# A change to a kernel

A Trainium2 kernel in raw Bass. Each change is traced through the code before it is run; then its result is given, and at the end why.

## The inputs

The reference program's inputs, by name, type and shape:

~~~text
L0_attn_a_x: float32 [4, 512, 128]
L0_attn_a_W1: float32 [128, 256]
L0_attn_a_b1: float32 [256]
L0_attn_a_W2: float32 [128, 256]
L0_attn_a_b2: float32 [256]
L0_attn_a_conv_w: float32 [256, 4]
L0_attn_a_conv_b: float32 [256]
L0_attn_a_A_log: float32 [256, 16]
L0_attn_a_x_proj_w: float32 [256, 96]
L0_attn_a_dt_proj_w: float32 [64, 256]
L0_attn_a_dt_proj_b: float32 [256]
L0_attn_a_D_skip: float32 [256]
L0_attn_a_Wo: float32 [256, 128]
L0_attn_a_bo: float32 [128]
L0_attn_b_Wqkv: float32 [384, 128]
L0_attn_b_bqkv: float32 [384]
L0_attn_b_Wd: float32 [128, 128]
L0_attn_b_bd: float32 [128]
L0_ffn_ln1_g: float32 [128]
L0_ffn_ln1_b: float32 [128]
L0_ffn_ln2_g: float32 [128]
L0_ffn_ln2_b: float32 [128]
L0_ffn_wq: float32 [128, 128]
L0_ffn_bq: float32 [128]
L0_ffn_wk: float32 [128, 128]
L0_ffn_bk: float32 [128]
L0_ffn_wv: float32 [128, 128]
L0_ffn_bv: float32 [128]
L0_ffn_wo: float32 [128, 128]
L0_ffn_bo: float32 [128]
L0_ffn_gate_w: float32 [128, 8]
L0_ffn_gate_b: float32 [8]
L0_ffn_w1: float32 [8, 128, 512]
L0_ffn_b1: float32 [8, 512]
L0_ffn_w2: float32 [8, 512, 128]
L0_ffn_b2: float32 [8, 128]
~~~

## The kernel

This version passes the check below. Parts that the changes do not touch are left out, as marked.

~~~python
# ... lines 1 to 4 stand in the diff
F32 = mybir.dt.float32
U32 = mybir.dt.uint32
BF16 = mybir.dt.bfloat16
ALU = mybir.AluOpType
ACT = mybir.ActivationFunctionType
AX = mybir.AxisListType
P = 128
B, S, H = 4, 512, 128
T = B * S
TPB = S // P
# ... lines 15 to 18 left out
NH, HD = 16, 8
E, F = 8, 512
FT = F // P
SCALE = float(HD) ** -0.5
# ... lines 23 to 38 left out
def lay_out(inputs):
# ... lines 40 to 48 left out
    def by_quadrant(m):
        return m.reshape(GROUPS, GROUP, HD, H).transpose(1, 0, 2, 3).reshape(P, H)
    def rotary(fn, other):
        angle = np.tile(np.arange(S, dtype=np.float32), (P, 1))
        return np.where((np.arange(P) % HD < 2)[:, None], fn(angle), np.float32(other)).astype(np.float32)
# ... lines 54 to 63 left out
    arrays = {
# ... lines 65 to 90 left out
        "cos": rotary(np.cos, 1.0), "sin": rotary(np.sin, 0.0) * np.where(np.arange(P) % HD == 0, -1, 1)[:, None].astype(np.float32),
        "head_sum": np.kron(np.eye(NH), np.ones((HD, 1))).astype(np.float32),
# ... lines 93 to 142 left out
        def sb(name, shape, dt=F32):
            return ctx.enter_context(nc.sbuf_tensor("m_" + name, shape, dt))
        ps = ctx.enter_context(nc.psum_tensor("m_ps", [P, 8 * S], F32))
        def bank(k, n=1):
# ... lines 147 to 709 left out
        last = nc.vector.bn_stats(buf["stats"][:, t, :], src(t))
# ... lines 711 to 714 left out
        last = nc.vector.bn_aggr(buf["mv"][:, t, :], buf["stats"][:, t, :])
# ... lines 716 to 720 left out
        last = nc.vector.tensor_scalar(buf["out"][:, t, :], src(t), buf["mv"][:, t, 0:1], buf["rstd"][:, t:t + 1],
                                       ALU.subtract, ALU.mult)
# ... lines 723 to 728 left out
PARTS = 3
QK_ROWS = PARTS * PARTS * HD
# ... lines 731 to 733 left out
GROUP = P // HEAD_COLS
# ... lines 735 to 745 left out
def query_rows(scr):
    return scr.rearrange("i d h s -> (i d) h s").unsqueeze(1).to_broadcast([PARTS * HD, PARTS, scr.shape[2], S]).rearrange(
# ... lines 748 to 752 left out
def rows_of_part(i):
    return slice(i * PARTS * HD, (i + 1) * PARTS * HD)
UNITS = NH * TPB
LAG = 32
QUARTERS = 4
EARLY = ((B - 1) * S - (E - 1) * P) // P
# ... lines 759 to 767 left out
V_COLS = HD + 1
V_ROW = NH * V_COLS + HEAD_COLS - V_COLS + 1
def ffn_phase(core, nc, tag, stores=False):
# ... lines 771 to 773 left out
    with ExitStack() as ctx:
        def sb(name, shape, dt=F32):
            return ctx.enter_context(nc.sbuf_tensor(tag + name, shape, dt))
# ... lines 777 to 789 left out
        operands = sb("operands", [P, 2 * NH * S])
        ops = operands[:, :].bitcast(BF16).rearrange("p (o i h s) -> p o i h s", o=2, i=2, h=NH)
# ... lines 792 to 799 left out
        o_nat = sb("o_nat", [P, TPB, NH, HD])
# ... lines 801 to 809 left out
        first = sb("first", [P, TPB])
# ... lines 811 to 833 left out
        def reuse(n):
            late[0] += n
            return operands[:, late[0] - n:late[0]]
# ... lines 837 to 849 left out
        names = ("route_early rows_early_out owner_early_out scattered_first passed wall_in ones_in v_set ids_in n_stats n_mv n_var n_rstd xh_out xb_out hn_out hT_ps hT_sb qk_ps qk_sb "
                 "split v_ps v_sb parts_stored max_ps max_out m_split mT_ps m_out "
# ... lines 852 to 869 left out
        def v_of(b, t, hd):
            return v_op[:, b % 3, t, hd * V_COLS:hd * V_COLS + HEAD_COLS]
# ... lines 872 to 877 left out
        def due(i, places):
            return next(((b, k) for k, place in enumerate(places) for b in range(B) if b * UNITS + place == i), None)
# ... lines 880 to 925 left out
        with nc.Block() as block:
            @block.gpsimd
            def _(pool):
# ... lines 929 to 942 left out
                def split(b):
                    pool.wait_ge(s["qk_sb"], 2 * b)
                    pool.wait_ge(s["parts_stored"], 16 * 2 * PARTS * (b - 1))
# ... lines 946 to 1004 left out
            def _(sp):
                def store_parts(b):
                    for j in range(PARTS):
                        sp.wait_ge(s["split"], (b - 1) * SPLIT_OPS + 2 * j + 1)
                        for i, scr in enumerate((q_scr[b, j], k_scr[b, :, j])):
                            sp.dma_start(scr.rearrange("d h s -> h d s"), part[:, i, j, :]).then_inc(s["parts_stored"], 16)
                    sp.wait_ge(s["parts_stored"], 16 * 2 * PARTS * b)
# ... lines 1012 to 1026 left out
                def load_walls(first):
                    for e in range(first, first + E // 4):
# ... lines 1029 to 1034 left out
                for b in range(B):
                    shifts(b, 0)
                    shifts(b, 1)
                    if b + 1 < B:
                        store_parts(b + 1)
# ... lines 1040 to 1071 left out
            def _(act):
# ... lines 1073 to 1082 left out
                def values(b):
# ... lines 1084 to 1086 left out
                    nc.scalar.copy(v_heads(b)[:, :, :, 0:HD], ps[:, SIDE, :].rearrange(
                        "p (t h d) -> p t h d", t=TPB, d=HD)).then_inc(s["v_sb"], 1)
# ... lines 1089 to 1181 left out
            def _(dve):
# ... lines 1183 to 1198 left out
                def maximum(b, u):
# ... lines 1200 to 1219 left out
                def divisors(b, g):
                    dve.wait_ge(s["oT_ps"], b * GROUPS + g + 1)
                    nc.vector.reciprocal(z_inv[:, :, :], o_of()[:, :, :, HD]).then_inc(s["z_out"], 1)
                def divided(b, g):
# ... lines 1224 to 1226 left out
                    nc.vector.tensor_tensor(o_nat[:, :, g * GROUP:(g + 1) * GROUP, :], o_of()[:, :, :, 0:HD],
                                            z_inv[:, :, :].unsqueeze(3).to_broadcast([P, TPB, GROUP, HD]),
# ... lines 1229 to 1269 left out
                def picked(b):
                    dve.wait_ge(s["rank_out"], b + 1)
                    nc.vector.tensor_reduce(first[:, :], lg[:, :, :], AX.X, ALU.max).then_inc(s["pick_out"], 1)
                def hot(b):
                    dve.wait_ge(s["pick_out"], b + 1)
                    nc.vector.tensor_tensor(onehot_b[:, :, :], down_count, first[:, :].unsqueeze(2).to_broadcast([P, TPB, E]),
                                            ALU.is_equal).then_inc(s["hotb_out"], 1)
                    nc.vector.tensor_tensor(onehot[:, :, :], down_count, first[:, :].unsqueeze(2).to_broadcast([P, TPB, E]),
# ... lines 1278 to 1375 left out
                def stage(j):
                    own = dve.value_load(owner_early[0:1, j:j + 1] if j < EARLY else owner[0:1, j - EARLY:j - EARLY + 1],
# ... lines 1378 to 1382 left out
                    nc.vector.tensor_copy(staged[:, j % STAGES, :].unsqueeze(1), wall[:, bass.ds(own, 1), :]).then_inc(s["stage_out"], 1)
# ... lines 1384 to 1391 left out
                for i in range((B + 2) * UNITS):
                    m, mu = divmod(i, UNITS)
                    last, before_last, after = m - 1, m - 2, m + 1
                    if m < B:
                        maximum(m, mu)
# ... lines 1397 to 1461 left out
            def _(pe):
# ... lines 1463 to 1483 left out
                def for_maximum(b, u):
                    hd, t, n = u // TPB, u % TPB, b * UNITS + u
                    if u % (GROUP * TPB) == 0:
                        pe.wait_ge(op_in[b % 2][hd // GROUP], 16 * (1 + PARTS) * (b // 2 + 1))
                    if n >= MAX_BANKS:
                        pe.wait_ge(s["max_out"], n - MAX_BANKS + 1)
                    nc.tensor.matmul(ps[:, MAXQ[n % MAX_BANKS], :], q_op(b, QK)[:, hd, t * P:(t + 1) * P],
                                     k_op(b, QK)[:, hd, :], start=True, stop=True).then_inc(s["max_ps"], 1)
# ... lines 1492 to 1496 left out
                def score(b, u):
                    q, hh, n = u // GROUP, u % GROUP, b * UNITS + u
                    g, t = q // TPB, q % TPB
                    if u == 0:
                        pe.wait_ge(s["ones_in"], 32)
                    if u % IN_QUARTER == 0:
                        pe.wait_ge(m_in[u // IN_QUARTER], 16 * (b + 1))
                    if n >= SCORE_BANKS:
                        pe.wait_ge(s["e_out"], n - SCORE_BANKS + 1)
                    hd = g * GROUP + hh
                    nc.tensor.matmul(ps[:, SCORE[n % SCORE_BANKS], :], k_op(b, QKS)[:, hd, t * P:(t + 1) * P],
                                     q_op(b, QKS)[:, hd, :], start=True, stop=True).then_inc(s["s_ps"], 1)
# ... lines 1509 to 1576 left out
                for i in range((B + 2) * UNITS):
# ... lines 1578 to 1580 left out
                    if m < B:
                        for_maximum(m, mu)
                    if 0 <= b < B:
                        score(b, u)
# ... lines 1585 to 1650 left out
BLK = 16
BLKS = P // BLK
TURNS = BLKS - 1
PADDED = GROUPS * (GROUP * HEAD_COLS + HD)
TURNED = GROUPS * (HEAD_COLS + HD)
SPAN = 2 * BLK
# ... lines 1657 to 1662 left out
LEAD = 6
# ... lines 1664 to 1667 left out
def delta_phase(core, nc):
# ... lines 1669 to 1671 left out
    with ExitStack() as ctx:
        def sb(name, shape, dt=F32):
            return ctx.enter_context(nc.sbuf_tensor("d_" + name, shape, dt))
# ... lines 1675 to 1678 left out
        var_eps = sb("var", [P, TPB])
        rstd = sb("rstd", [P, TPB])
        qk = sb("qk", [P, 2, S])
        swap = sb("swap", [P, 2, S])
        rest = sb("rest", [P, 2, S])
        xh = swap[:, 0, :].rearrange("p (t h) -> p t h", t=TPB)
        hT = rest[:, 0, :]
        part = sb("part", [P, 2, PARTS, S], BF16)
# ... lines 1687 to 1693 stand in the diff
        min_rest = sb("min_rest", [P, NH])
        max_part = sb("max_part", [PARTS * NH, P], BF16)
        sii = sb("sii", [P, 2, TPB, NH])
        diff = sb("diff", [P, NH])
        eii = sb("eii", [P, 4, NH])
        e_nat = sb("e_nat", [P, 3, NH, P])
        e_off = [None] + [sb(f"e_off{t}", [P, NH, t, P]) for t in range(1, TPB)]
        z_col = sb("z_col", [P, 2, NH])
# ... lines 1702 to 1716 left out
        names = ("set zero_set pad_in ln_stats ln_mv ln_var ln_rstd ln_done swapped rot1 rot2 rot3 prod_out split_q split_k parts_stored "
                 "first_in0 first_in1 first_in2 op_in0 op_in1 bias_out m_split diff_out eii_out vn_out m_stored m_in_even m_in_odd sums_out z_out z_spread e_stored e_in "
                 "blk_step x_stored x_in g_ps gT_sb gn_ps gn_sb at_ps hop_in at_sb an_ps an_sb "
                 "act_ps act_out dve_ps dve_out").split()
        s = {n: core.sem("d_" + n) for n in names}
        TILES_N = B * TPB
# ... lines 1723 to 1738 left out
        def of_head(t, hd):
            return t[:, hd * HEAD_COLS:(hd + 1) * HEAD_COLS]
        def heads_of(half):
            return slice(half * NH // 2, (half + 1) * NH // 2)
        def own_cols(t):
            return t.rearrange("p (g c) -> p g c", g=GROUPS)[:, :, 0:P].rearrange(
                "p g (q c) -> p g q c", q=GROUP)[:, :, :, 0:HD]
# ... lines 1746 to 1757 left out
        def in_program(n):
            return 0 <= n < TILES_N
        def heads_at_once(n):
            return max(1, GROUP // (n % TPB + 1)) if n % TPB < 2 else 1
        def maxima_in(n, h):
            first, second = n + 3, n + 4
            if in_program(first) and first % TPB == 0:
                return [(first, g) for g in {3: (0,), 4: (1,), 5: (2, 3)}.get(h, ())] + (
                    [(second, g) for g in {6: (0, 1), 7: (2, 3), 8: (4, 5), 9: (6, 7)}.get(h, ())])
            if in_program(second) and second % TPB == 1:
                return [(second, g) for g in {6: (0, 1), 7: (2, 3), 8: (4, 5), 9: (6, 7)}.get(h, ())]
            if in_program(second) and second % TPB >= 2 and h <= 9:
                start = (0, 1, 2, 4, 6, 8, 10, 12, 14, 15, 16)
                return [(second, g) for g in range(start[h], start[h + 1])]
            return []
        def maxima_done(n, h):
            first, second = n + 3, n + 4
            if in_program(first) and first % TPB == 0 and h == 6:
                return first
            if in_program(second) and second % TPB == 1 and h == 10:
                return second
            if in_program(second) and second % TPB >= 2 and h == 10:
                return second
            return None
        def block_sums_in(n, h):
            first, second = n + 2, n + 3
            if second == 0:
                return [(0, 2 * (h - 11)), (0, 2 * (h - 11) + 1)] if h in (11, 12) else []
# ... lines 1786 to 1792 stand in the diff
        def scores_in(n, h):
            m = n + 3
            if not in_program(m):
                return []
            t = m % TPB
            if m == 0:
                return [2 * (h - 9), 2 * (h - 9) + 1] if h in (9, 10) else []
            if t == 0:
# ... lines 1801 to 1810 stand in the diff
            return (-2, 12) if m == 1 else (m - 2, 2)
        def spread_at(m):
            return {0: (-3, 13), 1: (-2, 13)}.get(m, (m - 2, 3))
        def own_sum_at(m):
            return {0: (-3, 13), 1: (-2, 12)}.get(m, (m - 2, 0 if m % TPB else 1))
        def inverted_at(m):
            return {0: (-2, 1), 1: (-1, 1)}.get(m, (m - 2, 4))
        def batch_at(place, n, h):
            return next((b for b in range(B) if place(b) == (n, h)), None)
        def tile_at(place, n, h):
            return next((m for m in (n + 2, n + 3) if in_program(m) and place(m) == (n, h)), None)
        def later_tile_at(place, n, h):
            m = tile_at(place, n, h)
# ... lines 1824 to 1833 stand in the diff
        def dve_use(kind, n, i=0):
            dve_place[kind, n, i] = len(dve_place)
        for n in range(-LEAD, TILES_N):
            if n >= 1:
                dve_use("output", n - 1)
            for h in range(HOOKS):
                if later_tile_at(turned_sums_at, n, h) is not None:
                    dve_use("turned_sums", later_tile_at(turned_sums_at, n, h))
                if starts_in(n, 4) is not None and h == 6:
                    dve_use("own", starts_in(n, 4))
                if tile_at(inverted_at, n, h) is not None:
                    dve_use("sums_by_block", tile_at(inverted_at, n, h))
                if maxima_done(n, h - 1) is not None:
                    act_use("shifts", maxima_done(n, h - 1))
                for m, hd in maxima_in(n, h):
                    dve_use("maximum", m, hd)
                if batch_at(values_at, n, h) is not None:
                    dve_use("values", batch_at(values_at, n, h))
                for i in scores_in(n, h):
                    act_use("score", n + 3, i)
                if in_program(n + 1) and h in MT_HOOKS:
                    act_use("mt", n + 1, MT_HOOKS.index(h))
                if later_tile_at(sums_at, n, h) is not None:
                    act_use("sums", later_tile_at(sums_at, n, h))
                if goes_on(n, LEAD) is not None and h == 12:
                    act_use("hT", goes_on(n, LEAD))
                if goes_on(n, 5) is not None and h in (0, 1):
                    act_use("qk", goes_on(n, 5), h)
        dve_use("output", TILES_N - 1)
# ... lines 1863 to 1868 left out
        def dve_bank(kind, n, i=0):
            return ps[:, TO_DVE[dve_place[kind, n, i] % 3], :]
        def all_scores(n):
            return in_act("score", n, GROUPS_OF[n % TPB] - 1)
        def own_block_scores(n):
            return in_act("score", n, DIAG_GROUPS - 1)
        def all_mt(n):
            return in_act("mt", n, len(MT_HOOKS) - 1)
        def all_maxima(n):
            return in_dve("maximum", n, NH // heads_at_once(n) - 1)
        def previous_later(n):
            return n - 1 if (n - 1) % TPB else n - 2
        with nc.Block() as block:
            @block.gpsimd
            def _(pool):
# ... lines 1884 to 1918 left out
                for n in range(-LEAD, TILES_N):
                    if goes_on(n, LEAD) is not None:
                        inverse_root(goes_on(n, LEAD))
                    if n == 1 - LEAD:
# ... lines 1923 to 1928 left out
                    if in_program(n + 2):
                        inverse_block(n + 2)
                    if starts_in(n, LEAD) is not None:
                        output_bias(starts_in(n, LEAD))
            @block.sync
            def _(sp):
                def store_parts(b):
                    for j in range(PARTS):
# ... lines 1937 to 1950 stand in the diff
                        sp.dma_start(q_op[0:QK_ROWS, heads, :], query_rows(q_scr[b, :, :, heads, :])).then_inc(
                            s[f"op_in{half}"], 16)
                        for i in range(PARTS):
                            sp.dma_start(k_op[rows_of_part(i), heads, :], key_rows(k_scr[b, :, :, heads, :])).then_inc(
                                s[f"op_in{half}"], 16)
                def shifts(n):
                    t = n % TPB
                    sp.wait_ge(s["act_out"], in_act("shifts", n))
# ... lines 1959 to 1961 left out
                def blocks_out(n):
                    sp.wait_ge(s["act_out"], own_block_scores(n))
                    for k in range(BLKS):
                        own = slice(k * BLK, (k + 1) * BLK)
                        sp.dma_start(e_scr[n, k].rearrange("h i j -> i h j"), e_nat[own, n % 3, :, own]).then_inc(s["e_stored"], 16)
# ... lines 1967 to 1970 left out
                def inverses(n):
# ... lines 1972 to 1977 left out
                    for k in range(BLKS):
                        own = slice(k * BLK, (k + 1) * BLK)
                        sp.dma_start(xT[own, n % 2, :, own], x_scr[n, k].rearrange("h c i -> c h i")).then_inc(s["x_in"], 16)
                for i, op in enumerate((q_op, k_op)):
                    sp.dma_start(op[P // 2:P, :, :], core.dram["pad"][i].rearrange("j (h s) -> j h s", h=NH)).then_inc(
                        s["pad_in"], 16)
                for n in range(-LEAD, TILES_N):
                    if n == -1:
                        sp.wait_ge(s["zero_set"], 2)
                    if in_program(n + 1):
                        inverses(n + 1)
                    if in_program(n + 3) and (n + 3) % TPB != 0:
# ... lines 1990 to 2007 stand in the diff
                    act.wait_ge(s["act_ps"], in_act("hT", b))
                    if b >= 1:
                        act.wait_ge(s["split_q"], SPLIT_OPS * b)
                    if b < B:
                        nc.scalar.copy(hT, act_bank("hT", b)).then_inc(s["act_out"], 1)
                    else:
                        nc.scalar.activation(hT, act_bank("hT", b), ACT.Identity, bias=vec(core, "ln1_b"),
                                             scale=vec(core, "ln1_g")).then_inc(s["act_out"], 1)
# ... lines 2016 to 2022 left out
                def split_cast(b, j, i):
                    done = b * SPLIT_OPS
                    if j == 0:
# ... lines 2026 to 2029 left out
                        act.wait_ge(s["parts_stored"], 16 * 2 * PARTS * b)
# ... lines 2031 to 2033 left out
                def first_keys():
                    act.wait_ge(s["parts_stored"], 16 * 2 * PARTS)
# ... lines 2036 to 2049 left out
                def exponential(n, i):
# ... lines 2051 to 2055 left out
                    act.wait_ge(s["act_ps"], in_act("score", n, i))
                    bank = act_bank("score", n, i)
# ... lines 2058 to 2070 left out
                def sums_leave(n):
                    act.wait_ge(s["act_ps"], in_act("sums", n))
                    if later_tiles(n) >= 2:
                        act.wait_ge(s["dve_ps"], in_dve("turned_sums", previous_later(n)))
# ... lines 2075 to 2080 left out
                def beside(n, h):
                    m = maxima_done(n, h - 1)
                    if m is not None:
                        own_exponential(m)
                        shifts_leave(m)
                    for i in scores_in(n, h):
                        exponential(n + 3, i)
                    if in_program(n + 1) and h in MT_HOOKS:
                        multiplied(n + 1, MT_HOOKS.index(h))
                    if goes_on(n, 4) is not None:
                        for j, i in CASTS_AT.get(h, ()):
                            split_cast(goes_on(n, 4), j, i)
# ... lines 2093 to 2095 left out
                    if m is not None:
                        sums_leave(m)
                    if goes_on(n, LEAD) is not None and h == 12:
                        turned_in(goes_on(n, LEAD))
                    if goes_on(n, 5) is not None and h in (0, 1):
                        biased(goes_on(n, 5), h)
# ... lines 2102 to 2110 left out
                for n in range(-LEAD, TILES_N):
# ... lines 2112 to 2124 left out
            def _(dve):
# ... lines 2126 to 2133 left out
                swap_pairs = [i ^ 1 if i % HD < 2 else i for i in range(32)]
# ... lines 2135 to 2149 left out
                                                ALU.add).then_inc(s["ln_var"], 1)
                def normed(b):
                    dve.wait_ge(s["ln_rstd"], b + 1)
                    if b >= 1:
                        dve.wait_ge(s["dve_ps"], in_dve("own", b - 1))
                    for t in range(TPB):
                        last = nc.vector.tensor_scalar(xh[:, t, :], x_sb[:, b % B * TPB + t, :], mv[:, t, 0:1], rstd[:, t:t + 1],
                                                       ALU.subtract, ALU.mult)
# ... lines 2158 to 2164 stand in the diff
                def swapped(b, i):
                    dve.wait_ge(s["act_out"], in_act("qk", b, i))
                    nc.vector.stream_shuffle(swap[:, i, :], qk[:, i, :], swap_pairs).then_inc(s["swapped"], 1)
                def times_cos(b, i):
                    dve.wait_ge(s["swapped"], 2 * b + i + 1)
                    nc.vector.tensor_tensor(qk[:, i, :], qk[:, i, :], w["cos"], ALU.mult).then_inc(s["rot1"], 1)
                def times_sin(b, i):
                    dve.wait_ge(s["swapped"], 2 * b + i + 1)
# ... lines 2173 to 2177 left out
                def own_products(b):
                    dve.wait_ge(s["rot3"], 2 * b + 2)
                    nc.vector.tensor_tensor(swap[:, 0, :], qk[:, 0, :], qk[:, 1, :], ALU.mult).then_inc(s["prod_out"], 1)
# ... lines 2181 to 2185 left out
                def own_scores(b):
                    dve.wait_ge(s["dve_ps"], in_dve("own", b))
                    nc.vector.tensor_copy(sii[:, b % 2, :, :], dve_bank("own", b)[:, 0:TPB * NH].rearrange(
                        "p (t h) -> p t h", t=TPB)).then_inc(s["dve_out"], 1)
                def maximum(n, g):
                    heads, cols = heads_at_once(n), (n % TPB + 1) * P
                    dve.wait_ge(s["dve_ps"], in_dve("maximum", n, g))
                    nc.vector.tensor_reduce(row_min[:, n % 2, g * heads:(g + 1) * heads],
                                            dve_bank("maximum", n, g)[:, 0:heads * cols].rearrange("p (h c) -> p h c", h=heads),
                                            AX.X, ALU.max, negate=True).then_inc(s["dve_out"], 1)
                def own_difference(n):
                    b, t = bt(n)
                    dve.wait_ge(s["dve_out"], max(all_maxima(n), in_dve("own", b)))
# ... lines 2199 to 2208 left out
                    nc.vector.tensor_tensor(min_rest[:, :], minus, min_part[:, 0, :], ALU.subtract).then_inc(s["m_split"], 1)
                    dve.wait_ge(s["m_split"], done + 2)
                    nc.vector.tensor_copy(min_part[:, 1, :], min_rest[:, :]).then_inc(s["m_split"], 1)
                    dve.wait_ge(s["m_split"], done + 3)
                    nc.vector.tensor_tensor(min_rest[:, :], min_rest[:, :], min_part[:, 1, :], ALU.subtract).then_inc(s["m_split"], 1)
                    dve.wait_ge(s["m_split"], done + 4)
                    nc.vector.tensor_copy(min_part[:, 2, :], min_rest[:, :]).then_inc(s["m_split"], 1)
                def own_values(n):
# ... lines 2217 to 2223 stand in the diff
                    heads = slice(g * GROUP, (g + 1) * GROUP)
                    nc.vector.tensor_reduce(z_col[:, n % 2, heads], e_nat[:, n % 3, heads, :], AX.X, ALU.add).then_inc(s["sums_out"], 1)
                def own_sum(n):
                    dve.wait_ge(s["sums_out"], GROUPS * (n + 1))
                    dve.wait_ge(s["eii_out"], n + 1)
                    nc.vector.tensor_tensor(z_col[:, n % 2, :], z_col[:, n % 2, :], eii[:, n % 4, :], ALU.add).then_inc(s["z_out"], 1)
                def off_sum(n):
                    dve.wait_ge(s["z_out"], n + 1)
                    dve.wait_ge(s["dve_ps"], in_dve("turned_sums", n))
                    turned = dve_bank("turned_sums", n)[:, 0:P].rearrange("p (h c) -> p h c", h=GROUP)[:, :, 0:GROUPS]
# ... lines 2234 to 2236 left out
                def spread_sums(n):
# ... lines 2238 to 2241 left out
                    if n >= 1:
                        dve.wait_ge(s["dve_ps"], in_dve("sums_by_block", n - 1))
                    nc.vector.tensor_tensor(z_spread[:, :, :], z_col[:, n % 2, :].unsqueeze(1).to_broadcast([P, BLKS, NH]),
                                            w["blocks"].rearrange("p (k h) -> p k h", k=BLKS), ALU.mult).then_inc(s["z_spread"], 1)
                def inverted_sums(n):
                    dve.wait_ge(s["dve_ps"], in_dve("sums_by_block", n))
                    if n >= 1:
                        dve.wait_ge(s["blk_step"], BLK_STEPS * n)
                    nc.vector.reciprocal(zi_blk[:, :], dve_bank("sums_by_block", n)[:, 0:BLK]).then_inc(s["dve_out"], 1)
                def add_output(n):
                    dve.wait_ge(s["dve_ps"], in_dve("output", n))
                    dve.wait_ge(s["bias_out"], n // TPB + 1)
                    nc.vector.tensor_tensor(x_sb[:, n, :], x_sb[:, n, :], dve_bank("output", n)[:, 0:P], ALU.add).then_inc(s["dve_out"], 1)
                def beside(n, h):
# ... lines 2256 to 2258 left out
                    if m is not None:
                        own_sum(m)
                    m = later_tile_at(turned_sums_at, n, h)
                    if m is not None:
                        off_sum(m)
                    m = later_tile_at(spread_at, n, h)
                    if m is not None:
                        spread_sums(m)
                    if starts_in(n, 4) is not None and h == 7:
                        own_scores(starts_in(n, 4))
                    m = tile_at(inverted_at, n, h)
                    if m is not None:
                        inverted_sums(m)
                    m = maxima_done(n, h)
                    if m is not None:
# ... lines 2274 to 2276 left out
                    if m is not None:
                        own_values(m)
                    for m, g in maxima_in(n, h):
                        maximum(m, g)
# ... lines 2281 to 2283 left out
                    if m is not None and m % TPB == 0:
                        own_sum(m)
                    m = tile_at(spread_at, n, h)
                    if m is not None and m % TPB == 0:
                        spread_sums(m)
                    b = goes_on(n, LEAD)
                    if b is not None:
                        first = 0 if b == 1 else 3
                        if h == first:
                            norm_stats(b)
                        if h == first + 1:
                            norm_moments(b)
                        if h == first + 2:
# ... lines 2297 to 2299 left out
                    if n == -LEAD and h == 11:
                        set_up()
                    b = batch_at(values_at, n, h)
                    if b is not None:
                        values(b)
                    b = goes_on(n, 4)
                    if b is not None:
# ... lines 2307 to 2318 left out
                def right_side(n):
                    dve.wait_ge(s["vn_out"], n + 1)
                    if n % TPB:
                        dve.wait_ge(s["gn_ps"], later_tiles(n))
                        nc.vector.tensor_tensor(own_cols(g_pad[:, :]), turned_cols(), by_group(vn[:, n % 4, :, :]),
                                                ALU.add).then_inc(s["gn_sb"], 1)
                    else:
                        if n >= 1:
                            dve.wait_ge(s["at_ps"], (HOPS + 1) * (n - 1) + 1)
                        nc.vector.tensor_copy(own_cols(g_pad[:, :]), by_group(vn[:, n % 4, :, :])).then_inc(s["gn_sb"], 1)
                def turned_hop(n, k):
                    dve.wait_ge(s["at_ps"], (HOPS + 1) * n + k)
                    nc.vector.transpose(a_hop[:, :].rearrange("p (g c) -> p g c", g=GROUPS)[:, :, 0:HD],
                                        ps[:, STEP[n % 2], hop_span(k)]).then_inc(s["hop_in"], 1)
                for n in range(-LEAD, TILES_N):
# ... lines 2334 to 2345 left out
                add_output(TILES_N - 1)
            @block.tensor
            def _(pe):
# ... lines 2349 to 2352 left out
                def dve_free(kind, n, i=0):
                    if dve_place[kind, n, i] >= 3:
                        pe.wait_ge(s["dve_out"], dve_place[kind, n, i] - 2)
                    return dve_bank(kind, n, i)
# ... lines 2357 to 2362 left out
                def project_values(b):
                    pe.wait_ge(s["act_out"], in_act("hT", b))
                    bank = dve_free("values", b)
                    for t in range(TPB):
                        last = nc.tensor.matmul(bank[:, rows_of(t)], hT[:, rows_of(t)], w["d_wqkv"][:, 2 * H:3 * H],
                                                start=True, stop=True)
                    last.then_inc(s["dve_ps"], 1)
                def project(b, i):
                    pe.wait_ge(s["act_out"], in_act("hT", b))
                    weights = w["d_wqkv"][:, i * H:(i + 1) * H] if b < B else w[("f_wq", "f_wk")[i]]
                    nc.tensor.matmul(act_free("qk", b, i), weights, hT, start=True, stop=True).then_inc(s["act_ps"], 1)
                def own_scores(b, half):
                    if half == 0:
                        pe.wait_ge(s["prod_out"], b + 1)
                    bank = dve_free("own", b) if half == 0 else dve_bank("own", b)
                    for t in range(half * TPB // 2, (half + 1) * TPB // 2):
                        last = nc.tensor.matmul(bank[:, t * NH:(t + 1) * NH], swap[:, 0, rows_of(t)], w["head_sum"],
                                                start=True, stop=True)
                    if half == 1:
                        last.then_inc(s["dve_ps"], 1)
                def for_maximum(n, g):
                    b, t = bt(n)
                    heads, cols = heads_at_once(n), (t + 1) * P
                    if n == 0 and g == 0:
                        pe.wait_ge(s["pad_in"], 32)
                    if n < len(FIRST_COLS) and g == 0:
                        pe.wait_ge(s[f"first_in{n}"], 16 * 2 * PARTS)
                    if n >= TPB and t == 0 and g * heads in (0, NH // 2):
                        pe.wait_ge(s[f"op_in{2 * g * heads // NH}"], 16 * (1 + PARTS) * b)
                    bank = dve_free("maximum", n, g)
                    for hh in range(heads):
                        hd = g * heads + hh
                        nc.tensor.matmul(bank[:, hh * cols:(hh + 1) * cols], q_op[0:SHIFT_AT, hd, rows_of(t)],
                                         k_op[0:SHIFT_AT, hd, 0:cols], start=(hh == 0), stop=False)
                    own = bank[:, 0:heads * cols].rearrange("p (h c) -> p h c", h=heads)[:, :, rows_of(t)]
                    nc.tensor.matmul(own, w["ident_b"], w["mask_up"].unsqueeze(1).to_broadcast([P, heads, P]),
                                     start=False, stop=True).then_inc(s["dve_ps"], 1)
# ... lines 2400 to 2403 left out
                def score(n, i):
                    b, t = bt(n)
                    if i == 0:
                        pe.wait_ge(shift_in(n), 16 * (n // 2 + 1))
                    bank = act_free("score", n, i)
                    own = rows_of(t)
                    if i < DIAG_GROUPS:
                        nc.tensor.matmul(bank, w["ident_b"], w["mask_diag4"], start=True, stop=False)
                        for hh in range(GROUP):
                            hd = i * GROUP + hh
                            last = nc.tensor.matmul(bank[:, hh * P:(hh + 1) * P], q_op[:, hd, own], k_op[:, hd, own],
                                                    start=False, stop=(hh == GROUP - 1))
                    else:
                        heads = NH // OFF_GROUPS[t]
                        g = i - DIAG_GROUPS
                        for hh in range(heads):
                            hd = g * heads + hh
                            for j in range(t):
                                c = (hh * t + j) * P
                                last = nc.tensor.matmul(bank[:, c:c + P], k_op[:, hd, rows_of(j)], q_op[:, hd, own],
                                                        start=True, stop=True)
                    last.then_inc(s["act_ps"], 1)
# ... lines 2426 to 2436 left out
                def turn_sums(n):
                    pe.wait_ge(s["act_out"], in_act("sums", n))
                    nc.tensor.transpose(dve_free("turned_sums", n)[:, 0:P], z_off[:, :], core.ident[:, :]).then_inc(
                        s["dve_ps"], 1)
                def sums_by_block(n):
                    pe.wait_ge(s["z_spread"], n + 1)
                    nc.tensor.matmul(dve_free("sums_by_block", n)[:, 0:BLK], z_spread[:, :, :].rearrange("p k h -> p (k h)"),
                                     w["in_block"], start=True, stop=True).then_inc(s["dve_ps"], 1)
                def multiplied(n, i):
# ... lines 2446 to 2448 left out
                    for r in range(SPANS):
                        first = r * SPAN
                        for q in range(GROUP):
                            hd = i * GROUP + q
                            last = nc.tensor.matmul(bank[q * SPAN:(q + 1) * SPAN, SPAN_AT[r]:SPAN_AT[r] + P - first],
                                                    e_nat[:, n % 3, hd, first:first + SPAN], xT[:, n % 2, hd, first:P],
                                                    start=True, stop=True)
                    last.then_inc(s["act_ps"], 1)
                def beside(n, h):
                    if n >= 1 and h == 0:
                        output(n - 1)
                    m = later_tile_at(turned_sums_at, n, h)
                    if m is not None:
                        turn_sums(m)
                    if starts_in(n, 4) is not None and h in (6, 7):
                        own_scores(starts_in(n, 4), h - 6)
                    m = tile_at(inverted_at, n, h)
                    if m is not None:
                        sums_by_block(m)
# ... lines 2468 to 2477 stand in the diff
                    if m is not None:
                        sums(m)
                    if goes_on(n, LEAD) is not None and h == 12:
                        turn_in(goes_on(n, LEAD))
                    if batch_at(values_at, n, h) is not None:
                        project_values(batch_at(values_at, n, h))
                    if begins_early(n + 1) and h == 13:
                        first_tiles(n + 1)
                    if goes_on(n, 5) is not None and h in (0, 1):
                        project(goes_on(n, 5), h)
                def output(n):
                    pe.wait_ge(s["at_sb"], n + 1)
                    nc.tensor.matmul(dve_free("output", n)[:, 0:P], aT[:, n % 2, :], w["d_wd"], start=True, stop=True).then_inc(
                        s["dve_ps"], 1)
                def earlier_tiles(n, tiles):
                    t = n % TPB
                    for j in tiles:
                        for g in range(GROUPS):
                            for q in range(GROUP):
                                hd = g * GROUP + q
                                last = nc.tensor.matmul(ps[q * SPAN:(q + 1) * SPAN, STEP[n % 2], 0:P],
                                                        of_head(a_all[:, j, :], hd), e_off[t][:, hd, j, :],
# ... lines 2500 to 2514 left out
                def inverse(n):
# ... lines 2516 to 2518 left out
                    for g in range(GROUPS):
                        for q in range(GROUP):
                            hd = g * GROUP + q
                            last = nc.tensor.matmul(ps[q * SPAN:(q + 1) * SPAN, STEP[n % 2], 0:P], of_head(g_pad[:, :], hd),
                                                    xT[:, n % 2, hd, :], start=(g == 0), stop=(g == GROUPS - 1))
                    last.then_inc(s["at_ps"], 1)
                def hop(n, k):
# ... lines 2526 to 2530 left out
                    for g in range(GROUPS):
                        for q in range(GROUP):
                            own = slice(q * SPAN, q * SPAN + rows)
                            last = nc.tensor.matmul(
                                ps[q * SPAN:(q + 1) * SPAN, STEP[n % 2], r * SPAN + cols.start:r * SPAN + cols.stop],
                                a_hop[own, g * SPAN:(g + 1) * SPAN],
                                mT[own, n % 2, g, SPAN_AT[r] + cols.start:SPAN_AT[r] + cols.stop],
# ... lines 2538 to 2543 left out
                for n in range(-LEAD, TILES_N):
# ... lines 2545 to 2560 left out
                output(TILES_N - 1)
# ... lines 2562 to 2579 left out
def build(nc, arrays, layers=(0, 1, 2, 3)):
    core = Core()
    with ExitStack() as ctx:
# ... lines 2583 to 2599 left out
        core.q_scr = nc.dram_tensor("q_scr", [B + 1, PARTS, HD, NH, S], BF16, kind="Internal").ap()
        core.k_scr = nc.dram_tensor("k_scr", [B + 1, HD, PARTS, NH, S], BF16, kind="Internal").ap()
# ... lines 2602 to 2626 left out
def kernel(**inputs):
    from concourse import bacc
    from concourse.bass_utils import run_bass_kernel_spmd
# ... lines 2630 to 2634 left out
~~~

## The check

Each version is built for the chip and then run in the instruction-level simulator with its race detector on. The run must end, and the outputs must be finite and agree with the reference within bounds. A version can fail by a data race, a semaphore race, a deadlock, NaN or inf, wrong values, a read of memory that it has not written, or a refusal by the build. The simulator fills memory that was never written with NaN and refuses most reads of bytes that still belong to an earlier tile.

## Change 1, to the kernel above

~~~diff
--- before.py
+++ after.py
@@ -1,4 +1,5 @@
 from contextlib import ExitStack, contextmanager
+from itertools import zip_longest
 import numpy as np
 import concourse.bass as bass
 import concourse.mybir as mybir
@@ -1687,7 +1688,7 @@
         q_op = sb("q_op", [P, NH, S], BF16)
         k_op = sb("k_op", [P, NH, S], BF16)
         shift_rows = slice(SHIFT_AT, SHIFT_AT + PARTS)
-        v_raw = sb("v_raw", [P, 2, TPB, NH, HD])
+        v_raw = sb("v_raw", [P, 3, TPB, NH, HD])
         vn = sb("vn", [P, 4, NH, HD])
         row_min = sb("row_min", [P, 2, NH])
         min_part = sb("min_part", [P, PARTS, NH], BF16)
@@ -1786,7 +1787,9 @@
             if first == 0:
                 return [(1, 2 * (h - 8)), (1, 2 * (h - 8) + 1)] if h in (8, 9) else []
             if in_program(first) and first % TPB == 0 and h < 2:
-                return [(first, 2 * h), (first, 2 * h + 1)]
+                return [(first, h + 2)]
+            if in_program(second) and second % TPB == 0 and h >= 12:
+                return [(second, h - 12)]
             if in_program(second) and second % TPB and h in (8, 9, 12, 13):
                 return [(second, (8, 9, 12, 13).index(h))]
             return []
@@ -1801,10 +1804,10 @@
                 return [h - 10] if 10 <= h else []
             if m == 2:
                 return list(range(2 * (h - 4), min(2 * (h - 3), GROUPS_OF[t]))) if h >= 4 else []
-            each = 1 if t == 1 else 2
+            each = t if t != 2 else 2
             return list(range(each * (h - 2), min(each * (h - 1), GROUPS_OF[t]))) if h >= 2 else []
         def values_at(b):
-            return (1 - LEAD, 2) if b == 0 else (TPB * b - LEAD, 13)
+            return (1 - LEAD, 2) if b == 0 else (TPB * b - LEAD - ahead(b), 13)
         def sums_at(m):
             return (-2, 10) if m == 1 else (m - 2, 0)
         def turned_sums_at(m):
@@ -1824,10 +1827,13 @@
             return m if m is not None and m % TPB else None
         def begins_early(n):
             return in_program(n) and n % TPB >= 2
+        def ahead(b):
+            return (0, 1)[b] if b < 2 else TPB
+        def goes_on(n, lead):
+            return next((b for b in range(B + 1) if TPB * b - lead - ahead(b) == n), None)
         def starts_in(n, lead):
-            return (n + lead) // TPB if in_program(n + lead) and (n + lead) % TPB == 0 else None
-        def goes_on(n, lead):
-            return B if n + lead == TILES_N else starts_in(n, lead)
+            b = goes_on(n, lead)
+            return b if b != B else None
         act_place, dve_place = {}, {}
         def act_use(kind, n, i=0):
             act_place[kind, n, i] = len(act_place)
@@ -1937,14 +1943,15 @@
                         for i, scr in enumerate((q_scr[b, j], k_scr[b, :, j])):
                             sp.wait_ge(split_of(i), b * SPLIT_OPS + 2 * j + 1)
                             sp.dma_start(scr.rearrange("d h s -> h d s"), part[:, i, j, :]).then_inc(s["parts_stored"], 16)
-                    sp.wait_ge(s["parts_stored"], 16 * 2 * PARTS * (b + 1))
                 def first_queries():
+                    sp.wait_ge(s["parts_stored"], 16 * 2 * PARTS)
                     sp.wait_ge(s["pad_in"], 32)
                     for piece, cols in enumerate(FIRST_COLS[:2]):
                         for i in range(PARTS):
                             sp.dma_start(q_op[i:QK_ROWS:PARTS, :, cols], query_columns(q_scr[0, :, :, :, cols])).then_inc(
                                 s[f"first_in{piece}"], 16)
                 def operands(b):
+                    sp.wait_ge(s["parts_stored"], 16 * 2 * PARTS * (b + 1))
                     for half in range(2):
                         sp.wait_ge(s["act_ps"], in_act("score", b * TPB - 1, DIAG_GROUPS + (half + 1) * NH // 2 - 1))
                         heads = heads_of(half)
@@ -1990,18 +1997,17 @@
                         blocks_out(n + 3)
                     if in_program(n + 3) and (n + 3) % TPB == 0:
                         shifts(n + 3)
-                    if in_program(n + 4) and n % TPB == 0:
-                        store_parts((n + 4) // TPB)
-                        if n + 4 == 0:
-                            first_queries()
-                        else:
-                            operands((n + 4) // TPB)
+                    if in_program(n + 4) and n >= 0 and n % TPB == 0:
+                        operands((n + 4) // TPB)
                     if in_program(n + 4) and (n + 4) % TPB != 0:
                         shifts(n + 4)
+                    if goes_on(n, 4) is not None:
+                        store_parts(goes_on(n, 4))
+                    if n == -4:
+                        first_queries()
                     if in_program(n + 3) and (n + 3) % TPB == 0:
                         blocks_out(n + 3)
-                    if n + 4 == TILES_N:
-                        store_parts(B)
+                sp.wait_ge(s["parts_stored"], 16 * 2 * PARTS * (B + 1))
             @block.scalar
             def _(act):
                 def turned_in(b):
@@ -2158,7 +2164,7 @@
                     last.then_inc(s["ln_done"], 1)
                 def values(b):
                     dve.wait_ge(s["dve_ps"], in_dve("values", b))
-                    nc.vector.tensor_tensor(v_raw[:, b % 2, :, :, :],
+                    nc.vector.tensor_tensor(v_raw[:, b % 3, :, :, :],
                                             dve_bank("values", b).rearrange("p (t h d) -> p t h d", t=TPB, d=HD),
                                             row(core, "d_bv").rearrange("p (h d) -> p h d", d=HD).unsqueeze(1)
                                             .to_broadcast([P, TPB, NH, HD]), ALU.add).then_inc(s["dve_out"], 1)
@@ -2217,7 +2223,7 @@
                     b, t = bt(n)
                     dve.wait_ge(s["eii_out"], n + 1)
                     dve.wait_ge(s["dve_out"], in_dve("values", b))
-                    nc.vector.tensor_tensor(vn[:, n % 4, :, :], v_raw[:, b % 2, t, :, :],
+                    nc.vector.tensor_tensor(vn[:, n % 4, :, :], v_raw[:, b % 3, t, :, :],
                                             eii[:, n % 4, :].unsqueeze(2).to_broadcast([P, NH, HD]), ALU.mult).then_inc(s["vn_out"], 1)
                 def block_sums(n, g):
                     dve.wait_ge(s["act_out"], own_block_scores(n))
@@ -2468,10 +2474,11 @@
                     m = maxima_done(n, h - 1)
                     if m is not None:
                         turn_shifts(m)
-                    for i in scores_in(n, h):
-                        score(n + 3, i)
-                    for m, hd in maxima_in(n, h):
-                        for_maximum(m, hd)
+                    for i, maximum in zip_longest(scores_in(n, h), maxima_in(n, h)):
+                        if i is not None:
+                            score(n + 3, i)
+                        if maximum is not None:
+                            for_maximum(*maximum)
                     if in_program(n + 1) and h in MT_HOOKS:
                         multiplied(n + 1, MT_HOOKS.index(h))
                     m = later_tile_at(sums_at, n, h)
~~~

### Trace

1. Hunks in order.
- Import of `zip_longest`.
- `v_raw` grows from 2 to 3 slots (2 KiB per partition).
- `block_sums_in`: for the tiles with t=0 after tile 0, groups 0 and 1 move to hooks 12 and 13 of n=m-3, and 2 and 3 are at hooks 0 and 1 of n=m-2.
- `scores_in`: `each` becomes 3 for t=3.
- `values_at` moves earlier by `ahead(b)`.
- `ahead`, `goes_on` and `starts_in` are redefined.
- Sync: the `parts_stored` wait moves into `first_queries`, `operands` and the tail; `store_parts` runs at `goes_on(n, 4)`.
- DVE: `values` and `own_values` index `b % 3`.
- PE: `score` and `for_maximum` are interleaved.

2. New batch places, from `TPB * b - lead - ahead(b) == n` with ahead = 0, 1, 4, 4, 4.
- Lead 6: b=0..4 at n = -6, -3, -2, 2, 6.
- Lead 5: -5, -2, -1, 3, 7.
- Lead 4: -4, -1, 0, 4, 8.
- Values: (-5,2), (-3,13), (-2,13), (2,13).
Formerly every lead-4 place had n%4==0. Now b=1 has n=-1, where n%4==3.

3. Do three `v_raw` slots suffice? Batch 3 writes slot 0 at (2,13). Slot 0's last reader is `own_values(3)`, whose hook line is left out, but it needs `eii` of tile 3. `maxima_done` gives tile 3 at (-1,10), so the read is expected near there. Slots 1 and 2 are never rewritten. The size and both indices agree. Nothing printed speaks against it.

4. Does `sii[:, b % 2]` still have two batches of room? Batch 2 writes slot 0 at (0,7). Tile 3, the last of batch 0, has `maxima_done` at (-1,10), earlier in the DVE queue. Batch 3 writes slot 1 at (4,7), and tile 7 is done at (3,10). Both rewrites come after the last read.

5. Does the sync queue's new order hold?
- n=-4: `store_parts(0)`, then `first_queries` waits for 96, which is all that was issued.
- n=-1: `store_parts(1)`, total 192.
- n=0: `operands(1)` waits for 192 before `store_parts(2)` is issued, so no later DMA can fill that count.
- n=4: `operands(2)` waits for 288; batch 2 was stored at n=0, and batch 3 is issued afterwards.
- n=8: `operands(3)` waits for 384, then `store_parts(4)`; the tail waits for 480.
Each count is the full total of what has been issued. The Trainium skill's DMA page asks for the full increment before dependent reads, and that is what is waited for.

6. `scores_in` with `each=3` on t=3 covers `min(...)` up to `GROUPS_OF[t]` without gaps, since both range ends use `each`. `act_use` reads the same function, so the numbering follows. The zip keeps the order within each list, and score and maximum use separate bank rings (`act_place`, `dve_place`), so interleaving does not disturb either count.

7. `block_sums` at hook 12 waits for `own_block_scores(n)`, the last diagonal group. By `[h - 10]` that group is scored at hook 13, so the DVE stalls at hook 12 until PE and ACT pass hook 13. Whether a `turned_hop` closes that into a cycle depends on the main loops, which are left out. It stays open.

8. Does the DVE bank ring still number its uses in execution order? `dve_use("own", ...)` is placed at h==6. PE computes half 0 at h=6 and half 1 at h=7, incrementing `dve_ps` only on `if half == 1`. The DVE reads at `h == 7`. This tolerates the split only when no other use falls between.
For n=-4, 0, 4, n+4 is a multiple of 4 and n+3 is not, so `maxima_in` gives []. That held for every old place.
For b=1 now n=-1: second=3, 3%4>=2 and h<=9. `start[6]`=10 and `start[7]`=12, so h=6 gives (3,10) and (3,11). h=7 gives `start[7]`..`start[8]` = 12..14, hence (3,12) and (3,13). `heads_at_once(3)` is 1, so 16 groups is right.

9. The counts, with k the place of own(1). Places: own k, (3,10) k+1, (3,11) k+2, (3,12) k+3. `own` precedes the maxima in the placing loop. A place p waits for `dve_out >= p - 2`; PE and DVE each expect completion value p+1.
PE at (-1,6):
- half 0 into bank k%3, with no increment;
- `for_maximum(3,10)`: `dve_ps` = k+1;
- `for_maximum(3,11)`: `dve_ps` = k+2.
PE at (-1,7):
- half 1 of own: `dve_ps` = k+3;
- `for_maximum(3,12)`, bank (k+3)%3 = k%3, waits `dve_out >= k+1`.
DVE at (-1,6):
- `maximum(3,10)` waits for k+2 and makes `dve_out` k+1;
- `maximum(3,11)` waits for k+3, reached at half 1, and makes it k+2.
DVE at (-1,7): `own_scores(1)` reads bank k%3 and makes it k+3.

10. So the release that `for_maximum(3,12)` takes as "own(1) has been read" is really the increment of `maximum(3,10)`. Does anything else order it behind `own_scores(1)`? Between them on PE stand half 1 and scores of tile 2, and `act_free` is the ACT ring's guard. `dve_free` waits for nothing more. The own read raises `dve_out` only to k+3, and PE asks for k+1. The matmul with `start=(hh == 0)` therefore writes the same PSUM bank while, or before, the DVE copies `dve_bank("own", 1)[:, 0:TPB * NH]`. The PSUM page of the Trainium skill says that a TensorE write and a VectorE read on one bank and quadrant at once is a collision, and that nothing arbitrates.

11. Could it hang there instead? `maximum(3,10)` needs k+2, given by (3,11), whose guard is `dve_out >= k`, met by earlier uses. `maximum(3,11)` needs half 1, which carries no further wait. Half 0 needs `prod_out >= 2`; the hook of `own_products` is left out. If it lay at hook 6 after the maxima a cycle would form, but the printed lines do not show that. All `dve_ps` increments come from PE in order, so this is a misnumbering rather than a semaphore race.

12. Other batches: b=2 at n=0 and b=3 at n=4 have no maxima at hooks 6 and 7, so only b=1 is hit.

13. Weighing: the unordered bank reuse at (-1,7) follows from printed lines on every schedule. The possible stalls of steps 7 and 11 rest on unseen hooks. Wrong own scores of batch 1 would only be the consequence. The forecast is a data race reported on the PSUM bank shared by own(1) and maximum(3,12).

Verdict before the run: it fails with a data race (chance of passing: 8 in 100).

### Result

The version deadlocked.

~~~text
DeadlockException: Deadlock detected!
simulate(): machine quiescent with 10 timeline(s) still parked — deadlock:
  Core 0: DVE waits for PE, PE waits for DVE.
  Core 0: DVE is stuck at I-9817 (TensorScalarPtr, kernel.py:2162): d_dve_ps (Sem149) is 33 and must be >= 46. PE I-11328 (Matmult, kernel.py:2373) would add 1, but comes 9 instructions after I-11318, where PE is stuck; 194 more instructions would add to it.
  Core 0: PE is stuck at I-11318 (EventSemaphore, just before kernel.py:2367): d_ln_done (Sem108) is 2 and must be >= 3. DVE I-9820 (TensorScalarPtr, kernel.py:2162) would add 1, but comes 3 instructions after I-9817, where DVE is stuck; 2 more instructions would add to it.
  Core 0: PL is stuck at I-7208 (TensorTensor, kernel.py:1897): d_ln_done (Sem108) is 2 and must be >= 3. DVE I-9820 (TensorScalarPtr, kernel.py:2162) would add 1, but comes 3 instructions after I-9817, where DVE is stuck; 2 more instructions would add to it.
  Core 0: ACT is stuck at I-8827 (EventSemaphore, just before kernel.py:2018): d_act_ps (Sem147) is 22 and must be >= 23. PE I-11322 (Matmult, kernel.py:2367) would add 1, but comes 4 instructions after I-11318, where PE is stuck; 260 more instructions
~~~

## Trying a fix

DVE stands in `normed(2)` at n=-2, before writing `xh`, which is `swap[:, 0, :]`: it wants `dve_ps` 46, `in_dve("own", 1)`, and has 33. PE produces `own(1)` only at n=-1; it waits in `turn_in(2)` at (-2,12) for `ln_done` 3, which `normed(2)` must give. Pool needs that 3 too; ACT's `act_ps` 23 is `hT(2)`. The ACT line is cut. `ahead(2)` = 4 puts lead 6 of batch 2 before lead 4 of batch 1. `turned_in(2)`, waiting for `split_q`, would stall likewise. Lead-6 places must lie three apart: `min(b, 2)` gives -6, -3, 0, 4, 8. This keeps the buffers and the early starts. Lead 4 still meets maxima, so step 10's bank slip is mended by giving `own` hook 7 throughout.

~~~diff
--- before.py
+++ after.py
@@ -1829,5 +1829,5 @@
             return in_program(n) and n % TPB >= 2
         def ahead(b):
-            return (0, 1)[b] if b < 2 else TPB
+            return min(b, 2)
         def goes_on(n, lead):
             return next((b for b in range(B + 1) if TPB * b - lead - ahead(b) == n), None)
@@ -1846,5 +1846,5 @@
                 if later_tile_at(turned_sums_at, n, h) is not None:
                     dve_use("turned_sums", later_tile_at(turned_sums_at, n, h))
-                if starts_in(n, 4) is not None and h == 6:
+                if starts_in(n, 4) is not None and h == 7:
                     dve_use("own", starts_in(n, 4))
                 if tile_at(inverted_at, n, h) is not None:
@@ -2467,6 +2467,7 @@
                     if m is not None:
                         turn_sums(m)
-                    if starts_in(n, 4) is not None and h in (6, 7):
-                        own_scores(starts_in(n, 4), h - 6)
+                    if starts_in(n, 4) is not None and h == 7:
+                        for half in range(2):
+                            own_scores(starts_in(n, 4), half)
                     m = tile_at(inverted_at, n, h)
                     if m is not None:
~~~

Lead 4 now falls at -4, -1, 2, 6, 10, always before the next lead 6, so `own` and the splits precede `normed` and `turned_in`. The `parts_stored` totals stay exact: `operands` at 0, 4, 8 wait before the stores at 2, 6, 10. Both halves of `own` and its read share hook 7, matching the ring. No space is added. The remaining risk is step 7's wait at hook 12 and left-out hooks; a pass is somewhat likelier than not. Chance of passing: 66 in 100.

The patched version passed the check.

The patched version passed the simulator check and was not run on a chip. The new lead-6 places cure the deadlock. The hook-7 hunks were not tested alone.

"keeps the buffers and the early starts" is false of the starts: batches 2, 3 and 4 now begin two iterations earlier than in the kernel before change 1, not four. "must lie three apart" is unproven: two apart rests on left-out hooks, and the predicted `split_q` stall on left-out lines that raise `split_q`.

## Why change 1 failed

The rule comes from the code: each engine's program waits in its own order, so a wait can be met only if its producer does not itself stand behind something that the waiting engine has yet to do.

In the earlier kernel the wait in `normed` was safe: batch 2 was normalised at n=2, after own(1) at n=0. A chip would hang too (not run), as the Trainium skill's hang page says of unsatisfiable waits.

The trace in hindsight. No step visited `dve.wait_ge(s["dve_ps"], in_dve("own", b - 1))` in `normed`. Step 2 had both numbers, lead 6 of b=2 at n=-2 and lead 4 of b=1 at n=-1, but never compared them. Steps 3 and 4 checked `v_raw` and `sii`, not `swap`, although `xh = swap[:, 0, :]` is printed.

Step 11 looked for a cycle only around `own_products` and hook 6; the cycle closes earlier, through `ln_done`.

Steps 8 to 10 recount correctly: k is 45, and `for_maximum(3,12)` asks only for `dve_out` 46, which `maximum(3,10)` supplies. By the printed lines that bank reuse is a latent fault of the failing version, but no run shows it, because the machine stops at n=-2. Step 13's "on every schedule" is therefore false. The patched version lacks it: both halves of own are issued together and placed at hook 7. Step 7's open stall is no cycle in the patched run, and the patch leaves those lines alone.

To carry over. When a change moves pipeline stages of different batches by different amounts, tabulate each wait of one batch on another batch's work against the new place of its producer, and follow the program order of every engine between them, aliased buffers such as `xh` in `swap` included.
